# A change to a kernel

A Trainium2 kernel in raw Bass. Each change is traced through the code before it is run; then its result is given, and at the end why.

## The inputs

From the reference program:

~~~python
kernel_name = 'mk_adaln_d1_jaxref_r4_bd6188'
_drawn_inputs = setup_inputs
def setup_inputs(seed: int=0):
    np.random.seed(seed)
    _w = jnp.asarray
    def _L0_attn_setup():
        import jax, jax.numpy as jnp
        import numpy as np
        D_MODEL = 256
        N_HEADS = 16
        SEQ_LEN = 512
        BATCH = 4
        D_HEAD = D_MODEL // N_HEADS
        key = jax.random.key(seed)
        ks = jax.random.split(key, 5)
        s = 1.0 / np.sqrt(D_MODEL)
        x = jax.random.normal(ks[0], (BATCH, SEQ_LEN, D_MODEL), dtype=jnp.float32)
        W_qkv = jax.random.uniform(ks[1], (3 * D_MODEL, D_MODEL), jnp.float32, -s, s)
        b_qkv = jax.random.uniform(ks[2], (3 * D_MODEL,), jnp.float32, -s, s)
        W_o = jax.random.uniform(ks[3], (D_MODEL, D_MODEL), jnp.float32, -s, s)
        b_o = jax.random.uniform(ks[4], (D_MODEL,), jnp.float32, -s, s)
        return {'x': x, 'W_qkv': W_qkv, 'b_qkv': b_qkv, 'W_o': W_o, 'b_o': b_o}
    _L0_attn_in = _L0_attn_setup()
    def _L0_ffn_setup():
        import jax, jax.numpy as jnp
        import numpy as np
        D_MODEL, D_FF, N_EXPERTS, TOP_K = (256, 512, 8, 2)
        B, S = (2, 512)
        key = jax.random.key(seed)
        k1, k2, k3, k4 = jax.random.split(key, 4)
        scale = 0.02
        return {'x': jax.random.normal(k1, (B, S, D_MODEL), dtype=jnp.float32), 'gate_w': jax.random.normal(k2, (D_MODEL, N_EXPERTS), dtype=jnp.float32) * scale, 'w1': jax.random.normal(k3, (N_EXPERTS, D_MODEL, D_FF), dtype=jnp.float32) * scale, 'w2': jax.random.normal(k4, (N_EXPERTS, D_FF, D_MODEL), dtype=jnp.float32) * scale}
    _L0_ffn_in = _L0_ffn_setup()
    _L0_c = _w((lambda *s: np.random.randn(*s).astype(np.float32) * 0.05)(4, 256))
    _L0_wmod = _w((lambda *s: np.random.randn(*s).astype(np.float32) * 0.05)(256, 6 * 256) * 256 ** (-0.5))
    _d = {'L0_attn_x': _L0_attn_in['x'], 'L0_attn_W_qkv': _L0_attn_in['W_qkv'], 'L0_attn_b_qkv': _L0_attn_in['b_qkv'], 'L0_attn_W_o': _L0_attn_in['W_o'], 'L0_attn_b_o': _L0_attn_in['b_o'], 'L0_ffn_gate_w': _L0_ffn_in['gate_w'], 'L0_ffn_w1': _L0_ffn_in['w1'], 'L0_ffn_w2': _L0_ffn_in['w2'], 'L0_c': _L0_c, 'L0_wmod': _L0_wmod}
    _x0 = _d['L0_attn_x']
    _d['L0_attn_x'] = jax.random.normal(jax.random.fold_in(jax.random.key(seed), 1), (4, 1024, 256), dtype=_x0.dtype)
    del _x0
    return _d
def setup_inputs(seed=0):
    import zlib
    import numpy as np
    out = dict(_drawn_inputs(seed))
    spreads = {}
    factors = {'L0_attn_W_qkv': 7.467,
     'L0_attn_b_qkv': 8.0,
     'L0_attn_W_o': 5.903,
     'L0_attn_b_o': 21.513,
     'L0_ffn_gate_w': 4.912,
     'L0_ffn_w1': 4.274,
     'L0_ffn_w2': 4.233,
     'L0_c': 3.062,
     'L0_wmod': 3.011}
    for name, (base, spread) in spreads.items():
        noise = np.random.default_rng([zlib.crc32(name.encode()), seed]).standard_normal(out[name].shape)
        drawn = base * np.exp(spread * noise) if base else spread * noise
        out[name] = jnp.asarray(drawn.astype(out[name].dtype))
    for name, factor in factors.items():
        out[name] = (out[name] * factor).astype(out[name].dtype)
    return out
~~~

## The kernel

This version passes the check below. Parts that the changes do not touch are left out, as marked.

~~~python
from contextlib import ExitStack
import concourse.bass as bass
from concourse import mybir
F32 = mybir.dt.float32
FR = mybir.dt.float32r
BF16 = mybir.dt.bfloat16
I32 = mybir.dt.int32
U32 = mybir.dt.uint32
ACT = mybir.ActivationFunctionType
ALU = mybir.AluOpType
AX = mybir.AxisListType
B, T, D, H = 4, 1024, 256, 16
NT = T // 128
E, FF = 8, 512
NG = 4 * B
NEG = -1.0e30
EPS = 1e-5
NW = 24
LAG = 3
WARM = 16
SLOTS = 5
SEGS = ((0, 3), (3, 4))
NTILES = tuple(((b1 - b0) * T * 2 + E * 127) // 128 for b0, b1 in SEGS)
TILES = [(s, i) for s in range(len(SEGS)) for i in range(NTILES[s])]
NF = len(TILES)
ZEROS = [(i, a, min(a + 6, n)) for i, n in enumerate(NTILES) for a in range(0, n, 6)]
SPLIT_A, SPLIT_B = (6, 7, 0, 1, 2), (3, 4, 5)
def maxima_of(tiles):
    blocks = []
    for h in range(4):
        for q in tiles:
            blocks += [(h, q, 0, 4, False), (h, q, 4, q + 1, True)] if q >= 4 else [(h, q, 0, q + 1, True)]
    return blocks
MAXES_0 = maxima_of(range(4)) + maxima_of(range(4, 8))
MAXES_G = maxima_of(range(8))
NM0 = len(maxima_of(range(4)))
NM = len(MAXES_G)
LEAD = 31
AHEAD = (18, 7)
SCORES = [(f, j, p) for f in range(2) for j in range(4 * f + 4) for p in range(2)]
def maxima(g):
    return MAXES_G if g else MAXES_0
def ahead(g, f):
    return 0 if g else AHEAD[f]
ROWS = [(which, n, part) for which, parts in enumerate(((0, 0, 0, 1, 1, 2), (0, 1, 2, 0, 1, 0)))
        for part in range(3) for n in range(6) if parts[n] == part]
def slot_of(g):
    return (g - (NG - 3)) % 3
def is_cut(n):
    f, j, _ = SCORES[n]
    return j >= 4 * f
def schedule():
    order, at, now = [], {}, [0]
    def run(parts):
        for n, (delay, step) in enumerate(parts):
            if delay and n:
                at.setdefault(now[0] + delay, []).insert(0, [(0, step)] + parts[n + 1:])
                return
            order.append(step)
    def place(w, k, parts):
        at.setdefault(NW * w + k, []).append(parts)
    def stats(b):
        return ([(min(n, 1), ("stat", b, n)) for n in range(NT)]
                + [(1, ("rstd", 1, b, n, 2)) for n in range(3)])
    def stats0(half):
        return ([(0, ("stat", 0, 4 * half + n)) for n in range(4)]
                + [(0, ("rstd", 1, 0, n, half)) for n in range(3)])
    def ln2(b, wait=3, pace=1):
        parts, d = [], 0
        for n in range(NT):
            parts.append((d, ("stat2", b, n)))
            d = 1 if n % pace == pace - 1 else 0
        parts += [(d, ("rstd", 2, b, 0, 2)), (1, ("rstd", 2, b, 1, 2)), (1, ("rstd", 2, b, 2, 2)), (0, ("x2", b))]
        return parts + [(1 if tp else wait, ("h2", b, tp)) for tp in range(4)]
    def recip(u, wait=11):
        return [(0, ("lsum", u)), (wait, ("recip", u)), (1, ("lrec", u)), (1, ("lrep", u))]
    def logits(b, tp):
        return [(0, ("lgt", b, tp)), (1, ("lg", b, tp))]
    def route(s):
        return [(min(n, 1), ("route", s, n)) for n in range(8)]
    def gather(s, n):
        return [(0, ("gat", s, n)), (2, ("comb", s, n)), (1, ("out_st", s, n))]
    def one(*step):
        return [(0, step)]
    nw = NW
    for half in range(2):
        place(-3, 0, stats0(half) + [(0, ("mod",))] * (half == 0))
    for half in range(2):
        place(-3, 1, [(0, ("norm", 0, half))])
        if half:
            place(-3, 1, [(0, (kind, 0, which, 0)) for which in range(2) for kind in ("qk", "qk_hi", "qk_lo")])
            place(-3, 1, [(0, ("sd", 0, 0)), (0, ("rep", 0, 0))])
        place(-3, 1, [(0, ("tr", 0, k, half)) for k in range(2)])
    place(-3, 1, [(0, (kind, 0, which, 1)) for which in range(2) for kind in ("qk", "qk_hi", "qk_lo")])
    place(-3, 1, [(0, ("sd", 0, 1)), (0, ("rep", 0, 1))])
    for tp in range(4):
        place(-3, 2 + tp, one("v", 0, tp))
    for b in range(B):
        w = 4 * b - 3
        if b:
            for k, step in zip((0, 2, 3, 5, 7, 8),
                               (("norm", b, 0), ("tr", b, 0, 0), ("tr", b, 1, 0), ("norm", b, 1), ("tr", b, 0, 1), ("tr", b, 1, 1))):
                place(w, k, [(0, step)])
# ... lines 104 to 107 left out
        for tp in range(4):
# ... lines 109 to 112 left out
            place(2 * u - 3, 11 + 2 * n, [(0, ("qk", u, which, half)), (1, ("qk_hi", u, which, half)), (2, ("qk_lo", u, which, half))])
        if u:
            place(2 * u - 3, 23, one("sd", u, 2))
        if u < 2 * B - 1:
            place(2 * u + 2, 7, [(0, ("lsum", u)), (4, ("recip", u)), (1, ("lrec", u)), (2, ("lrep", u))])
            place(2 * u + 2, 17, one("div", u))
    place(0, 5, one("mod2"))
    place(0, 9, one("gates"))
    place(0, 13, one("bvo"))
    for z in range(len(ZEROS)):
        place(z // 5, 2 + 4 * (z % 5), one("zero", z))
    for b in range(B - 1):
        for tp, k in enumerate((20, 22, 23, 25)):
            place(4 * b + 4, k, one("out", b, tp))
    for b in range(B - 2):
        place(4 * b + 7, 10, ln2(b))
        for tp in range(4):
            place(4 * b + 8, 4 + 2 * tp, logits(b, tp))
    place(NG - 3, 1, ln2(B - 2, 4, 4))
    for tp in range(4):
        place(NG - 3, 11 + 2 * tp, logits(B - 2, tp))
    place(NG - 3, 20, route(0))
    for n in range(3 * NT):
        place(NG - 2, min(n + 3, nw + 1), one("scat", 0, n))
    for i in range(4):
        place(NG - 3, 4 + 4 * i, one("wload", 0, i))
        place(NG - 1, 2 + 3 * i, one("wload", 1, i))
    for g in range(NG):
        if g:
            place(g - 2, 2, one("rep", g, 2))
        for f, n in ((2, NM),) if g else ((0, NM0), (1, NM)):
            place(g, n // 2 - LEAD, [(0, ("cmax", g, f)), (3 if g else 2, ("crow", g, f))])
        if g < NG - 1:
            place(g + 1, LAG + 1, one("od", g))
        for n, (f, j, p) in enumerate(SCORES):
            if p == 1:
                place(g, n + LAG - ahead(g, f), one("pv", g, f, j))
    for t in range(-3 * nw, NG * nw + LAG + 1):
        now[0] = t
        w, k = divmod(t, nw)
        fill = []
# ... lines 154 to 156 left out
        score = (w, k) if 1 <= w < NG else None
        for f, n0, n1 in ((0, 0, 8), (1, 8, nw)):
            if n0 <= t + AHEAD[f] < n1:
                score = (0, t + AHEAD[f])
        if score:
            order.append(("score", *score, 0))
        if fill:
            order.append(fill[0])
        if score:
            order.append(("score", *score, 1))
        order += fill[1:]
        while at.get(t):
            run(at[t].pop(0))
# ... lines 170 to 175 left out
    def place(k, parts):
        at.setdefault(k, []).append(parts)
    place(0, recip(2 * B - 1, 2))
    place(6, one("div", 2 * B - 1))
    for tp in range(4):
        place(8 + tp, one("out", B - 1, tp))
    place(13, ln2(B - 1, 1, 4))
    for tp in range(4):
# ... lines 184 to 216 left out
            run(at[now[0]].pop(0))
        del at[now[0]]
    return order
def seg_tiles(s):
    return (SEGS[s][1] - SEGS[s][0]) * NT
SIGNALS = {
    "mod": {"px": 1, "mod": 2},
    "mod2": {"px": 1, "mod2": 6},
    "gates": {"px": 1, "gt": 1, "gd": 16, "gb": 16 * B},
    "stat": {"stat": 2},
    "stat2": {"stat": 2},
    "rstd": {"rstd": lambda k, b, n, h: (3, 8, 5)[n]},
    "norm": {"norm": 4},
    "tr": {"px": 1, "hT": 1},
    "v": {"px": 1, "v": 1},
    "qk": {"px": 1, "sf": 1},
    "qk_hi": {"hi": 1, "sub_d": lambda u, *_: int(u == 0), "sub_p": lambda u, *_: int(u > 0)},
    "qk_lo": {"mid": 1, "sub_d": lambda u, *_: int(u == 0), "sub_p": lambda u, *_: int(u > 0)},
    "sd": {"sd0": 32, "sd1": 32, "sd2": 32},
    "rep": {"rep_a": lambda g, half: 192 * (half == 0),
            **{f"rep{i}": (lambda g, half, i=i: 192 * (slot_of(g) == i and half > 0)) for i in range(3)}},
    "max": {"m": 1, "mx": 1},
    "cmax": {"cp": lambda g, f: 5 + (f > 0)},
    "crow": {"px": 1, "ct": 1, "cd": 16, "crow_a": lambda g, f: 16 * (f == 0), "crow": lambda g, f: 16 * (f > 0)},
    "score": {"st": 1, "exp": 1},
    "pv": {"pv": 1, "os": lambda g, f, j: int(j == 4 * f + 3)},
    "od": {"od0": lambda g: 80 * (g % 2 == 0), "od1": lambda g: 80 * (g % 2)},
# ... lines 244 to 268 left out
    "gat": {**{f"yg{i}": (lambda s, n, i=i: 32 * (n % 3 == i)) for i in range(3)},
            **{f"xr{i}": (lambda s, n, i=i: 16 * (n % 3 == i)) for i in range(3)}},
    "comb": {"comb": 4},
    "out_st": {f"o{i}": (lambda s, n, i=i: 16 * (n % 3 == i)) for i in range(3)},
}
FIRST = {"c0": 16, "gbb": 16 * B, "wm0": 16, "wm1": 16, "ld_xa": 16, "ld_x0": 16, "ld_x1": 16, "ld_x2": 16, "ld_x3": 16, "ld_w": 16, "ld_bq": 16, "ld_o": 48, "ld_gw": 16,
         "ld_io": 16, "const": 14, "neg": 1, "neg_p": 2, "cs": 1, "po0": 1}
PX_READER = {"mod": ("mod", 1), "mod2": ("mod2", 1), "gates": ("gt", 1), "tr": ("hT", 1), "v": ("v", 1), "qk": ("sf", 1),
             "crow": ("ct", 1), "bvo": ("bvo", 1), "out": ("oa", 1), "lgt": ("h2t", 1), "lg": ("lg", 1), "route": ("route", 1)}
EARLY = {("tr", 0, 0, 0): 0, ("tr", 0, 1, 0): 1, ("qk", 0, 0, 0): 3, ("qk", 0, 1, 0): 4, ("tr", 0, 0, 1): 2, ("tr", 0, 1, 1): 5,
         ("qk", 0, 0, 1): 6, ("qk", 0, 1, 1): 0, ("v", 0, 0): 3, ("v", 0, 1): 4, ("v", 0, 2): 5, ("v", 0, 3): 6}
XN_LAST = {"tr": "px", "gates": "gd", "out": "om", "lg": "px"}
class Signal:
    def __init__(self, sem):
        self.sem, self.n, self.before, self.after = sem, 0, {}, {}
class Lane:
    def __init__(self, eng):
        self.eng, self.seen = eng, {}
    def wait_ge(self, sig, value):
        if value > self.seen.get(sig, 0):
            self.eng.wait_ge(sig.sem, value)
            self.seen[sig] = value
def adaln_block(nc, x, wqkvT, b_qk, b_v, woT, b_o, gate_w, w1, w2, cT, wmod, iota, out):
    ctx = ExitStack()
    def sb(name, shape, dt=F32, c=None):
        return (c or ctx).enter_context(nc.sbuf_tensor(name, shape, dt))
    def ps(name, shape, c=None):
        return (c or ctx).enter_context(nc.psum_tensor(name, shape, F32))
    with ctx:
        ident = sb("ident", [128, 128])
        identb = sb("identb", [128, 128], BF16)
        MT = sb("MT", [128, 128], BF16)
        XB = sb("XB", [128, NT, D])
        G3 = sb("G3", [128, B, 3, D])
        SBB, CBB, GA = [G3[:, :, i, :] for i in range(3)]
        MOD = sb("MOD", [128, 12, B])
        MS = sb("MS", [128, 4, B])
        LG = sb("LG", [128, B * NT, E])
        V8 = sb("V8", [128, B * NT, 8])
        I8 = sb("I8", [128, B * NT, 8], U32)
        IF = sb("IF", [128, B * NT, 2])
        TW = sb("TW", [128, 2, B * NT])
        OH = sb("OH", [128, 2, B * NT, E], BF16)
        OM = sb("OM", [128, B * NT, E], BF16)
        CC = sb("CC", [128, 25, E])
        TI = sb("TI", [128, E], I32)
        TC = sb("TC", [128, E + 1])
        TF = sb("TF", [128, E])
        DS = sb("DS", [128, 2, B * NT], U32)
        TQ = sb("TQ", [1, 64])
        TE = sb("TE", [1, len(SEGS), 64], I32)
        IO = sb("IO", [128, 64])
        LOW = sb("LOW", [128, 128], BF16)
        ONE = sb("ONE", [128, 128], BF16)
        XN = sb("XN", [128, 4, D])
        H2 = XN[:, 0:2, :].rearrange("p a (k n) -> p (a k) n", k=2)
        BNS = sb("BNS", [128, 2, 6])
        MV = sb("MV", [128, B * NT, 2])
        RS = sb("RS", [128, B * NT])
        RT = sb("RT", [128, B * NT])
        VE = sb("VE", [128, B * NT])
        GW = sb("GW", [128, 2, E])
        att = ExitStack()
        XA = sb("XA", [128, (B - 1) * NT, D], F32, att)
        hT = sb("hT", [128, 2, T], F32, att)
        W = sb("W", [128, 2, 768], F32, att)
        SF = sb("SF", [128, 2, 512], F32, att)
        V = [sb("V0", [128, NT, H, 17], F32, att)]
        SP = sb("SP", [128, 3, 2, T], BF16, att)
        QK = sb("QK", [128, 3, 4, 2, T], BF16, att)
        PR = sb("PR", [128, SLOTS, 2, 512], F32, att)
        V.append(sb("V1", [128, NT, H, 17], F32, att))
        MK = sb("MK", [128, 512], BF16, att)
        OS = sb("OS", [128, 2, T], F32, att)
        JK = sb("JK", [128, 2, 512], BF16, att)
        MXA = sb("MXA", [128, 2, 4, 8], F32, att)
        MXF = sb("MXF", [128, 2, 4, 4], F32, att)
        CR = sb("CR", [128, 4, 8], F32, att)
        CP = sb("CP", [128, 3, 4, 8], BF16, att)
        CPH = sb("CPH", [128, 2, 3, 4, 4], BF16, att)
        CT = sb("CT", [96, 2, 128], BF16, att)
        BO = sb("BO", [128, D], F32, att)
        OP = sb("OP", [128, 2, T], F32, att)
        LP = sb("LP", [128, T], F32, att)
        LC = LP[:, 0:64]
        BVB = LP[:, 0:256].rearrange("p (c n) -> p c n", c=2)
        WO = sb("WO", [128, 2, D], F32, att)
        BQ = sb("BQ", [128, 4], F32, att)
        BV = sb("BV", [128, 2], F32, att)
        CS = sb("CS", [128, 2, B], F32, att)
        TM = sb("TM", [128, 2, D], F32, att)
        GBO = TM[:, 0, :]
# ... lines 361 to 364 left out
        XL = sb("XL", [128, 3, D], F32, ffn)
        XT = sb("XT", [128, 2, 2, 2, 128], FR, ffn)
        HS = sb("HS", [128, 2, FF], F32, ffn)
        HT = sb("HT", [128, 2, 2, 4, 128], FR, ffn)
        YO = sb("YO", [128, 4, D], F32, ffn)
# ... lines 370 to 374 left out
        YG = sb("YG", [128, 3, 2, D], F32, ffn)
        XR = sb("XR", [128, 3, D], F32, ffn)
        AC = sb("AC", [128, 3, D], F32, ffn)
        GB = sb("GB", [128, B, D], F32, ffn)
        ffn.close()
        LOWS, HIGHS = (W1L, W2L), (W1H, W2H)
        PX = ps("PX", [128, 512])
        pat = ExitStack()
        PS = [ps(f"PS{i}", [128, 512], pat) for i in range(3)]
        PM = [ps(f"PM{i}", [128, 512], pat) for i in range(3)]
        PO = ps("PO", [128, 512], pat)
        pat.close()
        pff = ExitStack()
        PXT = ps("PXT", [128, 4, 128], pff)
        PH = [ps(f"PH{i}", [128, 512], pff) for i in range(2)]
        PHT = [ps(f"PHT{i}", [128, 4, 128], pff) for i in range(2)]
        PY = [ps(f"PY{i}", [128, 512], pff) for i in range(2)]
        pff.close()
        CD = nc.dram_tensor("CD", [NG, 96, 128], BF16).ap()
        CDH = nc.dram_tensor("CDH", [2, 48, 128], BF16).ap()
        SD = nc.dram_tensor("SD", [2 * B, 3, 2, 128, T], BF16).ap()
        LD = nc.dram_tensor("LD", [2 * B, 8, T], F32).ap()
        GD = nc.dram_tensor("GD", [32, 128], F32).ap()
        X2 = nc.dram_tensor("X2", [B, T, D], F32).ap()
        XS = [nc.dram_tensor(f"XS{i}", [128 * n, D], F32).ap() for i, n in enumerate(NTILES)]
        YS = [nc.dram_tensor(f"YS{i}", [128 * n, D], F32).ap() for i, n in enumerate(NTILES)]
        LR = nc.dram_tensor("LR", [2 * B, 8, T], F32).ap()
        order = schedule()
        names = dict.fromkeys(n for by in (FIRST, *SIGNALS.values()) for n in by)
        S = {n: Signal(ctx.enter_context(nc.semaphore(f"s_{n}"))) for n in names}
# ... lines 405 to 427 left out
        def after(name, *step):
            return S[name], S[name].after[step]
        def px_free(lane, step):
            if px_before[step] is not None:
                name, add = PX_READER[px_before[step][0]]
                lane.wait_ge(S[name], S[name].before[px_before[step]] + add)
        def xn_free(lane, step):
            if xn_before[step] is not None:
                name = XN_LAST[xn_before[step][0]]
                lane.wait_ge(*after(name, *xn_before[step]))
        def bank(step):
            return (*PM, *PS, PX)[EARLY.get(step, 6)]
        def bank_free(lane, i):
            name, add = PX_READER[px_seen[i][0]]
            lane.wait_ge(S[name], S[name].before[px_seen[i]] + add)
        def sub_done(lane, key, stage):
            lane.wait_ge(*after("sub_d" if key[0] == 0 else "sub_p", stage, *key))
        def sd_done(lane, u, part, half=2):
            lane.wait_ge(*after(f"sd{part}", "sd", u, half if u else min(half, 1)))
        def xt(n0, n1):
            return XA[:, n0:n1, :] if n0 < (B - 1) * NT else XB[:, n0 - (B - 1) * NT:n1 - (B - 1) * NT, :]
        def x2_tiles(b):
            return X2[b].rearrange("(t p) d -> p t d", p=128)
        def store_wait(lane, s):
            last = {}
            for t, (seg, _) in enumerate(TILES):
                if seg == s:
                    last[t % 4] = t
            for y, t in last.items():
                lane.wait_ge(*after(f"ys{y}", "ystore", t))
        def od_wait(lane, g):
            lane.wait_ge(*after(f"od{g % 2}", "od", g))
        def sync_program(eng):
# ... lines 461 to 473 left out
            eng.dma_start(GW[:, :, :], gate_w.rearrange("(k p) n -> p k n", p=128)).then_inc(S["ld_gw"].sem, 16)
            eng.dma_start(IO[:, :], iota.partition_broadcast(128)).then_inc(S["ld_io"].sem, 16)
            for step in order:
                kind, *a = step
                if kind == "zero":
# ... lines 479 to 481 left out
                    eng.dma_start(XS[i][128 * a0:128 * a1, :].rearrange("(a p) n -> p a n", p=128),
                                  TM[:, 0:1, :].broadcast_to([128, a1 - a0, D])).then_inc(S["zero"].sem, 16)
                elif kind == "gates":
                    sp.wait_ge(*after("gt", "gates"))
                    eng.dma_start(GD, XN[0:32, 0, 0:128]).then_inc(S["gd"].sem, 16)
                    sp.wait_ge(*after("gd", "gates"))
                    for b in range(B):
                        eng.dma_start(G3[:, b, :, :].rearrange("p t (k n) -> p t k n", k=2),
                                      GD.rearrange("(t k b) n -> b t k n", k=2, b=B)[b, 0:3].partition_broadcast(128)
                                      ).then_inc(S["gb"].sem, 16)
                elif kind == "rep":
                    g, half = a
                    r, u, r0 = slot_of(g), g // 2, 64 * (g % 2)
                    sl = slice(512 * (half == 1), T - 512 * (half == 0))
                    if g >= 3:
                        sp.wait_ge(*after("st", "score", g - 3, len(SCORES) - 1, 1))
                    if g == 1:
                        sp.wait_ge(*after(f"rep{slot_of(0)}", "rep", 0, 1))
                    for which, n, part in ROWS:
                        sd_done(sp, u, part, half)
                        eng.dma_start(QK[16 * n:16 * n + 16, r, :, which, sl],
                                      SD[u, part, which, r0:r0 + 64, sl].rearrange("(h r) t -> r h t", r=16)
                                      ).then_inc(S["rep_a" if half == 0 else f"rep{r}"].sem, 16)
                elif kind == "sd":
                    u, half = a
# ... lines 507 to 523 left out
                elif kind == "od":
# ... lines 525 to 530 left out
                    else:
                        sp.wait_ge(*after("px", "mod2"))
                    for i in range(4):
                        row = 16 * ((4 * gi + i) % 8)
                        eng.dma_start(OP[row:row + 16, c, :], OS[32 * i:32 * i + 16, g % 2, :]).then_inc(S[f"od{g % 2}"].sem, 16)
                    eng.dma_start(LD[g // 2, h0:h0 + 4, :], OS[16:128:32, g % 2, :]).then_inc(S[f"od{g % 2}"].sem, 16)
                elif kind == "lsum":
# ... lines 538 to 542 left out
                    else:
                        sp.wait_ge(*after("px", "bvo"))
                    eng.dma_start(LC[:, :], LD[u].rearrange("h (a n) -> (h a) n", a=16)).then_inc(S["lsum"].sem, 16)
                elif kind == "lrec":
# ... lines 547 to 557 left out
                elif kind == "wload":
                    i, n = a
                    if i == 0:
                        sp.wait_ge(*after("px", "qk", 2 * B - 1, 1, 1))
                        sub_done(sp, (2 * B - 1, 1, 1), "qk_lo")
                        sp.wait_ge(*after("pv", "pv", NG - 5, 1, 7))
# ... lines 564 to 603 left out
        def gpsimd_program(eng):
            po = Lane(eng)
            const = S["const"].sem
            done = {n: 0 for n in ("const", "sub_p", "neg_p", "gbo", "div_p", "om", "bias", "h2", "sp_p")}
            newest = []
            def turn(name):
                if newest:
                    po.wait_ge(S[newest[0]], done[newest[0]])
                done[name] += 1
                newest[:] = [name]
# ... lines 614 to 618 left out
            turn("const")
            eng.memset(MK[:, :], 0.0).then_inc(const, 1)
            turn("const")
            eng.affine_select(out=MK[:, 384:512], in_=MK[:, 384:512], compare_op=ALU.is_ge, fill=NEG, base=0,
                              pattern=[[-1, 128]], channel_multiplier=1).then_inc(const, 1)
            turn("const")
            eng.memset(identb[:, :], 0.0).then_inc(const, 1)
            turn("const")
            eng.affine_select(out=identb[:, :], in_=identb[:, :], compare_op=ALU.not_equal, fill=1.0, base=0,
# ... lines 628 to 645 left out
            for step in order:
# ... lines 647 to 657 left out
                    turn("sub_p")
                    eng.tensor_tensor(SP[:, 2, which, sl], SF[:, ring_sf[u, which, half] % 2, :], SP[:, 1, which, sl],
                                      ALU.subtract).then_inc(S["sub_p"].sem, 1)
                elif kind == "max" and a == [0, 0]:
                    po.wait_ge(*after("m", *step))
                    for g in (1, 2):
                        turn("neg_p")
                        eng.memset(QK[96:99, slot_of(g), :, 1, :], -1.0).then_inc(S["neg_p"].sem, 1)
                elif kind == "div" and a[0] != 6:
                    u = a[0]
                    po.wait_ge(*after("lrep", "lrep", u))
                    turn("div_p")
                    eng.tensor_tensor(OP[:, u % 2, :], OP[:, u % 2, :], LP[:, :], ALU.mult).then_inc(S["div_p"].sem, 1)
                elif kind == "out":
# ... lines 672 to 674 left out
                    turn("om")
                    eng.tensor_tensor(buf, buf, GA[:, b:b + 1, :].broadcast_to([128, 2, D]), ALU.mult).then_inc(S["om"].sem, 1)
                    xs = xt(b * NT + 2 * tp, b * NT + 2 * tp + 2)
                    po.wait_ge(S["om"], S["om"].before[step] + 1)
# ... lines 679 to 681 left out
                elif kind == "bias":
                    b, tp = a
                    xs = xt(b * NT + 2 * tp, b * NT + 2 * tp + 2)
                    if tp == 0:
                        po.wait_ge(*after("gb", "gates"))
                        po.wait_ge(*after("bvo", "bvo"))
                        po.wait_ge(S["zero"], S["zero"].n)
                        turn("gbo")
                        eng.tensor_tensor(GBO, GA[:, b, :], BO[:, :], ALU.mult).then_inc(S["gbo"].sem, 1)
                    po.wait_ge(*after("norm", "norm", b, 1))
                    turn("bias")
                    eng.tensor_tensor(xs, xs, GBO.unsqueeze(1).broadcast_to([128, 2, D]), ALU.add).then_inc(S["bias"].sem, 1)
                elif kind == "h2":
                    b, tp = a
                    xs = xt(b * NT + 2 * tp, b * NT + 2 * tp + 2)
                    po.wait_ge(*after("h2a", *step))
                    turn("h2")
                    eng.tensor_tensor(xs, xs, CBB[:, b:b + 1, :].broadcast_to([128, 2, D]), ALU.mult).then_inc(S["h2"].sem, 1)
                    po.wait_ge(S["h2"], S["h2"].before[step] + 1)
                    turn("h2")
                    eng.tensor_tensor(xs, xs, SBB[:, b:b + 1, :].broadcast_to([128, 2, D]), ALU.add).then_inc(S["h2"].sem, 1)
                elif kind == "scat":
                    s, n = a
# ... lines 705 to 707 left out
                    for k in range(2):
                        eng.indirect_dma_start(
                            XS[s], bass.IndirectOffsetOnAxis(ap=DS[:, k, n:n + 1], axis=0), xt(n, n + 1)[:, 0, :], None,
                            bounds_check=128 * NTILES[s] - 1, oob_is_err=True).then_inc(S[f"scat{s}"].sem, 16)
                elif kind == "split" and a[1] == 1:
                    i = a[0]
# ... lines 714 to 719 left out
                elif kind == "gat":
# ... lines 721 to 726 left out
                    for k in range(2):
                        eng.indirect_dma_start(
                            YG[:, r, k, :], None, YS[s], bass.IndirectOffsetOnAxis(ap=DS[:, k, n:n + 1], axis=0),
                            bounds_check=128 * NTILES[s] - 1, oob_is_err=True).then_inc(S[f"yg{r}"].sem, 16)
        def scalar_program(eng):
            ac = Lane(eng)
            eng.dma_start(CS[:, :, :], cT.rearrange("(k p) b -> p k b", p=128)).then_inc(S["c0"].sem, 16)
            eng.dma_start(WM0[:, :, :], wmod.rearrange("(k p) n -> p k n", p=128)[:, :, 0:512]).then_inc(S["wm0"].sem, 16)
            eng.dma_start(W[:, :, :], wqkvT.rearrange("(k p) n -> p k n", p=128)).then_inc(S["ld_w"].sem, 16)
            ac.wait_ge(S["c0"], 16)
            eng.activation(CS[:, :, :], CS[:, :, :], ACT.Silu).then_inc(S["cs"].sem, 1)
            for step in order:
                kind, *a = step
# ... lines 740 to 772 left out
                elif kind == "qk_hi":
                    u, which, half = a
                    ac.wait_ge(*after("sf", "qk", u, which, half))
                    if u > 0:
                        sd_done(ac, u - 1, 0)
                    eng.activation(SP[:, 0, which, half * 512:(half + 1) * 512], SF[:, ring_sf[u, which, half] % 2, :],
                                   ACT.Copy).then_inc(S["hi"].sem, 1)
                elif kind == "score":
# ... lines 781 to 785 left out
                    if m // 2 >= SLOTS:
                        ac.wait_ge(S["pv"], (m // 2 - SLOTS) // 2 + 1)
                    eng.activation(PR[:, slot, i, c0:512], PS[m % 3][:, c0:512], ACT.Exp, scale=0.25).then_inc(S["exp"].sem, 1)
                elif kind == "pv":
                    g, f, j = a
                    if j == 4 * f + 3:
                        ac.wait_ge(*after("pv", *step))
                        if g >= 2:
                            od_wait(ac, g - 2)
                        eng.activation(OS[:, g % 2, 512 * f:512 * f + 512], PO[:, :], ACT.Copy).then_inc(S["os"].sem, 1)
                elif kind == "out":
                    b, tp = a
# ... lines 798 to 853 left out
        def vector_program(eng):
            dv = Lane(eng)
            def newton(ve, rs, rt, c):
                eng.tensor_tensor(rt, rs, rs, ALU.mult).then_inc(S["rstd"].sem, 1)
                dv.wait_ge(S["rstd"], c + 1)
                eng.tensor_tensor(rt, rt, ve, ALU.mult).then_inc(S["rstd"].sem, 1)
                dv.wait_ge(S["rstd"], c + 2)
                eng.tensor_scalar(rt, rt, -0.5, 1.5, ALU.mult, ALU.add).then_inc(S["rstd"].sem, 1)
                dv.wait_ge(S["rstd"], c + 3)
                eng.tensor_tensor(rs, rs, rt, ALU.mult).then_inc(S["rstd"].sem, 1)
                dv.wait_ge(S["rstd"], c + 4)
            eng.memset(QK[96:99, slot_of(0), :, 1, :], -1.0).then_inc(S["neg"].sem, 1)
            eng.memset(PO[:, :], 0.0).then_inc(S["po0"].sem, 1)
            for step in order:
                kind, *a = step
                if kind == "mod":
                    dv.wait_ge(*after("px", *step))
                    eng.tensor_copy(MOD[:, 0:4, :].rearrange("p a b -> p (a b)"), PX[:, 0:4 * B]).then_inc(S["mod"].sem, 1)
                    dv.wait_ge(S["mod"], 1)
                    eng.tensor_scalar(MOD[:, 2:4, :], MOD[:, 2:4, :], 1.0, None, ALU.add).then_inc(S["mod"].sem, 1)
                elif kind == "mod2":
                    mod2, G, sgn = S["mod2"], MOD[:, 8:12, :], MS[:, :, :]
                    dv.wait_ge(*after("px", *step))
                    eng.tensor_copy(MOD[:, 4:12, :].rearrange("p a b -> p (a b)"), PX[:, 0:8 * B]).then_inc(mod2.sem, 1)
                    dv.wait_ge(mod2, 1)
                    eng.tensor_scalar(MOD[:, 6:8, :], MOD[:, 6:8, :], 1.0, None, ALU.add).then_inc(mod2.sem, 1)
                    eng.tensor_scalar(sgn, G, 0.0, 2.0, ALU.is_ge, ALU.mult).then_inc(mod2.sem, 1)
                    dv.wait_ge(mod2, 3)
                    eng.tensor_scalar(sgn, sgn, -1.0, None, ALU.add).then_inc(mod2.sem, 1)
                    dv.wait_ge(mod2, 4)
                    eng.tensor_tensor(G, G, sgn, ALU.mult).then_inc(mod2.sem, 1)
                    dv.wait_ge(mod2, 5)
                    eng.scalar_tensor_tensor(out=G, in0=G, scalar=0.25, in1=sgn, op0=ALU.max, op1=ALU.mult).then_inc(mod2.sem, 1)
                elif kind in ("stat", "stat2"):
                    b, n = a
# ... lines 889 to 898 left out
                elif kind == "rstd":
# ... lines 900 to 902 left out
                    if n == 0:
                        dv.wait_ge(*after("stat", "stat" if turn == 1 else "stat2", b, 3 if h == 0 else NT - 1))
                        eng.tensor_scalar(ve, MV[:, sl, 1], EPS, None, ALU.add).then_inc(S["rstd"].sem, 1)
                        dv.wait_ge(S["rstd"], c + 1)
# ... lines 907 to 936 left out
                elif kind == "bvo":
                    dv.wait_ge(S["ld_o"], 48)
                    dv.wait_ge(*after("px", "mod"))
                    for c in range(2):
                        eng.tensor_copy(BVB[:, c, :], BV[:, c:c + 1].broadcast_to([128, 128])).then_inc(S["bvb"].sem, 1)
                    dv.wait_ge(*after("px", *step))
                    eng.tensor_tensor(BO[:, :], PX[:, 0:D], BO[:, :], ALU.add).then_inc(S["bvo"].sem, 1)
                elif kind == "max":
                    g, n = a
# ... lines 946 to 950 left out
                    if diag:
# ... lines 952 to 955 left out
                        eng.tensor_tensor_reduce(JK[:, jk % 2, 0:w], PM[m % 3][:, 0:w], MK[:, 512 - w:512], 1.0, -3.0e38,
                                                 ALU.add, ALU.max, MXA[:, mb, h, qt:qt + 1]).then_inc(S["mx"].sem, 1)
                    else:
                        eng.tensor_reduce(MXF[:, mb, h, qt - 4:qt - 3], PM[m % 3][:, 0:w], AX.X, ALU.max).then_inc(S["mx"].sem, 1)
                elif kind == "cmax":
                    g, f = a
# ... lines 962 to 1116 left out
        def tensor_program(eng):
            pe = Lane(eng)
            expert = {}
            def expert_of(t):
                s, i = TILES[t]
                pe.wait_ge(*after("route", "route", s, 6))
                return eng.value_load(TE[0:1, s, i:i + 1], min_val=0, max_val=E - 1)
            def products(out_, stat, high, low, v, n):
                for j, (part, wt) in enumerate(((0, high), (0, low), (1, high))):
                    for c in range(n):
                        last = eng.matmul(out_, stat[:, part, c, :], wt[:, bass.ds(v, 1), c, :].rearrange("p a n -> p (a n)"),
                                          start=(j == 0 and c == 0), stop=(j == 2 and c == n - 1))
                return last
            def mod_columns(WM, cols):
                for i, col in enumerate(cols):
                    for k in range(2):
                        last = eng.matmul(PX[:, i * B:(i + 1) * B], WM[:, k, col:col + 128], CS[:, k, :], start=(k == 0),
                                          stop=(k == 1))
                return last
# ... lines 1136 to 1138 left out
            for step in order:
                kind, *a = step
                if kind == "mod":
                    pe.wait_ge(S["cs"], 1)
                    pe.wait_ge(S["wm0"], 16)
                    mod_columns(WM0, (0, 128, 256, 384)).then_inc(S["px"].sem, 1)
# ... lines 1145 to 1148 left out
                elif kind == "gates":
                    pe.wait_ge(*after("mod2", "mod2"))
                    px_free(pe, step)
                    eng.transpose(PX[0:32, 0:128], MOD[:, 4:12, :].rearrange("p a b -> p (a b)"),
                                  ident[:, :]).then_inc(S["px"].sem, 1)
                elif kind == "tr":
# ... lines 1155 to 1158 left out
                    for j in range(4):
                        last = eng.transpose(bank(step)[:, j * 128:(j + 1) * 128], XN[:, j, k * 128:(k + 1) * 128], ident[:, :])
                    last.then_inc(S["px"].sem, 1)
                elif kind == "v":
                    b, tp = a
# ... lines 1164 to 1166 left out
                    for j in range(2):
                        n = 2 * tp + j
                        for k in range(2):
                            last = eng.matmul(bank(step)[:, j * 256:(j + 1) * 256], hT[:, k, n * 128:(n + 1) * 128], W[:, k, 512:768],
                                              start=(k == 0), stop=(k == 1))
                    last.then_inc(S["px"].sem, 1)
                elif kind == "qk":
                    u, which, half = a
                    col = which * 256 + u % 2 * 128
                    pe.wait_ge(S["ld_w"], 16)
                    pe.wait_ge(*after("hT", "tr", u // 2, 1, half))
                    px_free(pe, step)
                    eng.matmul(bank(step)[:, :], W[:, 0, col:col + 128], hT[:, 0, half * 512:(half + 1) * 512], start=True, stop=False)
                    eng.matmul(bank(step)[:, :], W[:, 1, col:col + 128], hT[:, 1, half * 512:(half + 1) * 512], start=False,
                               stop=True).then_inc(S["px"].sem, 1)
                elif kind == "max":
                    g, n = a
                    h, qt, k0, k1, _ = maxima(g)[n]
                    m, r = ring_m[step], slot_of(g)
                    if g == 0 and n < NM0:
                        pe.wait_ge(*after("rep_a", "rep", 0, 0))
                    else:
                        pe.wait_ge(*after(f"rep{r}", "rep", g, 2 if g else 1))
                    if m >= 3:
                        pe.wait_ge(S["mx"], m - 2)
                    else:
                        bank_free(pe, m)
                    eng.matmul(PM[m % 3][:, 0:128 * (k1 - k0)], QK[0:96, r, h, 0, qt * 128:(qt + 1) * 128],
                               QK[0:96, r, h, 1, k0 * 128:k1 * 128], start=True, stop=True).then_inc(S["m"].sem, 1)
                elif kind == "crow":
                    g, f = a
                    n, cp = (96, CP) if f == 2 else (48, CPH[:, f])
                    px_free(pe, step)
                    pe.wait_ge(*after("cp", "cmax", g, f))
                    eng.transpose(PX[:, :].bitcast(BF16)[0:n, 0:128], cp.rearrange("p s h q -> p (s h q)") if f < 2 else
                                  cp[:, :, :, :].rearrange("p s h q -> p (s h q)"), identb[:, :]).then_inc(S["px"].sem, 1)
                elif kind == "bvo":
                    pe.wait_ge(*after("bvb", "bvo"))
                    px_free(pe, step)
                    eng.matmul(PX[:, 0:D], BVB[:, 0, :], WO[:, 0, :], start=True, stop=False)
                    eng.matmul(PX[:, 0:D], BVB[:, 1, :], WO[:, 1, :], start=False, stop=True).then_inc(S["px"].sem, 1)
                elif kind == "score":
                    g, n, i = a
                    f, j, pair = SCORES[n]
                    c0, m, r, h = 128 * max(0, j - 4 * f), ring_s[step], slot_of(g), 2 * pair + i
                    pe.wait_ge(*after("crow", "crow", g, 2 if g else 1) if g or f else after("crow_a", "crow", 0, 0))
                    pe.wait_ge(S["neg"], 1)
                    if g > 0:
                        pe.wait_ge(S["neg_p"], 2)
                    if m >= 3:
                        pe.wait_ge(S["exp"], m - 2)
                    else:
                        bank_free(pe, 3 + m)
                    last = eng.matmul(PS[m % 3][:, c0:512], QK[0:99, r, h, 1, j * 128:(j + 1) * 128],
                                      QK[0:99, r, h, 0, 512 * f + c0:512 * f + 512], start=True, stop=True)
                    if is_cut(n):
                        pe.wait_ge(S["const"], 8)
                        last = eng.matmul(PS[m % 3][:, c0:c0 + 128], identb[:, :], MT[:, :], start=False, stop=True,
                                          skip_group_check=True)
                    last.then_inc(S["st"].sem, 1)
                elif kind == "pv":
                    g, f, j = a
# ... lines 1229 to 1235 left out
                    elif j == 0:
                        pe.wait_ge(S["po0"], 1)
                        pe.wait_ge(S["const"], 10)
                    for i in range(4):
                        last = eng.matmul(PO[32 * i:32 * i + 17, c0:512], V[g // 4 % 2][:, j, 4 * (g % 4) + i, :],
                                          PR[:, (m - 1 + i // 2) % SLOTS, i % 2, c0:512], start=(j == 0), stop=(j == 4 * f + 3),
                                          skip_group_check=True)
                    last.then_inc(S["pv"].sem, 1)
                elif kind == "out":
                    b, tp = a
# ... lines 1246 to 1248 left out
                    for j in range(2):
                        n = 2 * tp + j
                        for c in range(2):
                            last = eng.matmul(PX[:, j * 256:(j + 1) * 256], OP[:, c, n * 128:(n + 1) * 128], WO[:, c, :],
                                              start=(c == 0), stop=(c == 1))
                    last.then_inc(S["px"].sem, 1)
                elif kind == "lgt":
                    b, tp = a
# ... lines 1257 to 1259 left out
                    for i in range(4):
                        last = eng.transpose(PX[:, i * 128:(i + 1) * 128],
                                             xt(n0, n0 + 2)[:, i // 2, (i % 2) * 128:(i % 2 + 1) * 128], ident[:, :])
                    last.then_inc(S["px"].sem, 1)
                elif kind == "lg":
                    pe.wait_ge(S["ld_gw"], 16)
                    px_free(pe, step)
                    pe.wait_ge(*after("h2t", "lgt", *a))
                    for i in range(4):
                        last = eng.matmul(PX[:, (i // 2) * E:(i // 2 + 1) * E], H2[:, i, :], GW[:, i % 2, :],
                                          start=(i % 2 == 0), stop=(i % 2 == 1))
                    last.then_inc(S["px"].sem, 1)
                elif kind == "route" and a[1] == 3:
                    s = a[0]
# ... lines 1274 to 1280 left out
                    for i in range(nt):
                        last = eng.matmul(PX[:, i * E:nt * E], ONE[:, :] if i else LOW[:, :], om[:, 0:(nt - i) * E],
                                          start=(i == 0), stop=(i == nt - 1), skip_group_check=True)
                    last.then_inc(S["px"].sem, 1)
                elif kind == "turnx":
                    t = a[0]
# ... lines 1287 to 1295 left out
                elif kind == "up":
# ... lines 1297 to 1305 left out
                    if t + 1 < NF:
                        expert[t + 1] = expert_of(t + 1)
                    last.then_inc(S["fh"].sem, 1)
                elif kind == "turnh":
                    t = a[0]
# ... lines 1311 to 1313 left out
                    for c in range(4):
                        last = eng.transpose(PHT[t % 2][:, c, :], HS[:, t % 2, c * 128:(c + 1) * 128], ident[:, :])
                    last.then_inc(S["ft"].sem, 1)
                elif kind == "down":
                    t = a[0]
# ... lines 1319 to 1326 left out
        def _(eng):
            sync_program(eng)
        @block.gpsimd
        def _(eng):
            gpsimd_program(eng)
        @block.scalar
        def _(eng):
            scalar_program(eng)
        @block.vector
        def _(eng):
            vector_program(eng)
        @block.tensor
        def _(eng):
            tensor_program(eng)
def kernel(**inputs):
# ... lines 1342 to 1361 left out
    for name, a in src.items():
        a = np.ascontiguousarray(a)
        arrays[f"in_{name}"] = a
        args.append(nc.dram_tensor(f"in_{name}", a.shape, mb.dt.from_np(a.dtype), kind="ExternalInput").ap())
    args.append(nc.dram_tensor("out_0", (4, 1024, 256), mb.dt.float32, kind="ExternalOutput").ap())
# ... lines 1367 to 1370 left out
~~~

## The check

Each version is built for the chip and then run in the instruction-level simulator with its race detector on. The run must end, and the outputs must be finite and agree with the reference within bounds. A version can fail by a data race, a semaphore race, a deadlock, NaN or inf, wrong values, a read of memory that it has not written, or a refusal by the build. The simulator fills memory that was never written with NaN and refuses most reads of bytes that still belong to an earlier tile. The race detector takes semaphore waits and drains, with what follows from them, as order. Queue order serves between TensorE's matmuls and transposes, except in the row-tile case below; on another engine it does not order a compute instruction's write after an earlier compute instruction's read, whatever the distance. It also counts as data races, when nothing orders them, two engines on one PSUM bank and 32-partition quadrant, reads included; two matmuls from different row tiles of one tiling mode into one bank and quadrant; and two Pool instructions in which different Q7 cores both read or both write the same 16 partitions, the cores being counted from each operand's start partition. A wait on an engine's compute instruction covers its earlier compute instructions. Most reads of SBUF or PSUM bytes last written under another tensor's name are refused, padding included.

## Change 1, to the kernel above

~~~diff
--- before.py
+++ after.py
@@ -94,7 +94,7 @@
     place(-3, 1, [(0, (kind, 0, which, 1)) for which in range(2) for kind in ("qk", "qk_hi", "qk_lo")])
     place(-3, 1, [(0, ("sd", 0, 1)), (0, ("rep", 0, 1))])
     for tp in range(4):
-        place(-3, 2 + tp, one("v", 0, tp))
+        place(0, (-60, -60, -9, -5)[tp], one("v", 0, tp))
     for b in range(B):
         w = 4 * b - 3
         if b:
@@ -116,9 +116,9 @@
         if u < 2 * B - 1:
             place(2 * u + 2, 7, [(0, ("lsum", u)), (4, ("recip", u)), (1, ("lrec", u)), (2, ("lrep", u))])
             place(2 * u + 2, 17, one("div", u))
-    place(0, 5, one("mod2"))
-    place(0, 9, one("gates"))
-    place(0, 13, one("bvo"))
+    place(0, 18, one("mod2"))
+    place(0, 20, one("gates"))
+    place(0, 22, one("bvo"))
     for z in range(len(ZEROS)):
         place(z // 5, 2 + 4 * (z % 5), one("zero", z))
     for b in range(B - 1):
@@ -138,10 +138,12 @@
         place(NG - 3, 4 + 4 * i, one("wload", 0, i))
         place(NG - 1, 2 + 3 * i, one("wload", 1, i))
     for g in range(NG):
-        if g:
+        if g > 1:
             place(g - 2, 2, one("rep", g, 2))
         for f, n in ((2, NM),) if g else ((0, NM0), (1, NM)):
             place(g, n // 2 - LEAD, [(0, ("cmax", g, f)), (3 if g else 2, ("crow", g, f))])
+        if g == 0:
+            place(0, NM0 // 2 - LEAD + 3, one("rep", 1, 2))
         if g < NG - 1:
             place(g + 1, LAG + 1, one("od", g))
         for n, (f, j, p) in enumerate(SCORES):
@@ -160,6 +162,8 @@
                 score = (0, t + AHEAD[f])
         if score:
             order.append(("score", *score, 0))
+        elif fill and t < -AHEAD[0]:
+            order.append(("warm", t))
         if fill:
             order.append(fill[0])
         if score:
@@ -220,6 +224,7 @@
 def seg_tiles(s):
     return (SEGS[s][1] - SEGS[s][0]) * NT
 SIGNALS = {
+    "warm": {},
     "mod": {"px": 1, "mod": 2},
     "mod2": {"px": 1, "mod2": 6},
     "gates": {"px": 1, "gt": 1, "gd": 16, "gb": 16 * B},
@@ -234,7 +239,7 @@
     "qk_lo": {"mid": 1, "sub_d": lambda u, *_: int(u == 0), "sub_p": lambda u, *_: int(u > 0)},
     "sd": {"sd0": 32, "sd1": 32, "sd2": 32},
     "rep": {"rep_a": lambda g, half: 192 * (half == 0),
-            **{f"rep{i}": (lambda g, half, i=i: 192 * (slot_of(g) == i and half > 0)) for i in range(3)}},
+            **{f"rep{i}": (lambda g, half, i=i: (208 if g >= 3 else 192) * (slot_of(g) == i and half > 0)) for i in range(3)}},
     "max": {"m": 1, "mx": 1},
     "cmax": {"cp": lambda g, f: 5 + (f > 0)},
     "crow": {"px": 1, "ct": 1, "cd": 16, "crow_a": lambda g, f: 16 * (f == 0), "crow": lambda g, f: 16 * (f > 0)},
@@ -272,11 +277,11 @@
     "out_st": {f"o{i}": (lambda s, n, i=i: 16 * (n % 3 == i)) for i in range(3)},
 }
 FIRST = {"c0": 16, "gbb": 16 * B, "wm0": 16, "wm1": 16, "ld_xa": 16, "ld_x0": 16, "ld_x1": 16, "ld_x2": 16, "ld_x3": 16, "ld_w": 16, "ld_bq": 16, "ld_o": 48, "ld_gw": 16,
-         "ld_io": 16, "const": 14, "neg": 1, "neg_p": 2, "cs": 1, "po0": 1}
+         "ld_io": 16, "const": 14, "neg": 3, "neg_p": 4, "cs": 1, "po0": 1}
 PX_READER = {"mod": ("mod", 1), "mod2": ("mod2", 1), "gates": ("gt", 1), "tr": ("hT", 1), "v": ("v", 1), "qk": ("sf", 1),
              "crow": ("ct", 1), "bvo": ("bvo", 1), "out": ("oa", 1), "lgt": ("h2t", 1), "lg": ("lg", 1), "route": ("route", 1)}
 EARLY = {("tr", 0, 0, 0): 0, ("tr", 0, 1, 0): 1, ("qk", 0, 0, 0): 3, ("qk", 0, 1, 0): 4, ("tr", 0, 0, 1): 2, ("tr", 0, 1, 1): 5,
-         ("qk", 0, 0, 1): 6, ("qk", 0, 1, 1): 0, ("v", 0, 0): 3, ("v", 0, 1): 4, ("v", 0, 2): 5, ("v", 0, 3): 6}
+         ("qk", 0, 0, 1): 6, ("qk", 0, 1, 1): 0, ("v", 0, 0): 3, ("v", 0, 1): 4, ("v", 0, 2): 6, ("v", 0, 3): 6}
 XN_LAST = {"tr": "px", "gates": "gd", "out": "om", "lg": "px"}
 class Signal:
     def __init__(self, sem):
@@ -345,6 +350,7 @@
         MXF = sb("MXF", [128, 2, 4, 4], F32, att)
         CR = sb("CR", [128, 4, 8], F32, att)
         CP = sb("CP", [128, 3, 4, 8], BF16, att)
+        ZR = sb("ZR", [3, T], BF16, att)
         CPH = sb("CPH", [128, 2, 3, 4, 4], BF16, att)
         CT = sb("CT", [96, 2, 128], BF16, att)
         BO = sb("BO", [128, D], F32, att)
@@ -497,6 +503,10 @@
                         sp.wait_ge(*after("st", "score", g - 3, len(SCORES) - 1, 1))
                     if g == 1:
                         sp.wait_ge(*after(f"rep{slot_of(0)}", "rep", 0, 1))
+                    if g >= 3:
+                        sp.wait_ge(S["neg"], 3)
+                        eng.dma_start(QK[96:99, r, :, 0, :], ZR[:, :].unsqueeze(1).broadcast_to([3, 4, T])
+                                      ).then_inc(S[f"rep{r}"].sem, 16)
                     for which, n, part in ROWS:
                         sd_done(sp, u, part, half)
                         eng.dma_start(QK[16 * n:16 * n + 16, r, :, which, sl],
@@ -661,8 +671,9 @@
                 elif kind == "max" and a == [0, 0]:
                     po.wait_ge(*after("m", *step))
                     for g in (1, 2):
-                        turn("neg_p")
-                        eng.memset(QK[96:99, slot_of(g), :, 1, :], -1.0).then_inc(S["neg_p"].sem, 1)
+                        for which, value in ((0, 0.0), (1, -1.0)):
+                            turn("neg_p")
+                            eng.memset(QK[96:128, slot_of(g), :, which, :], value).then_inc(S["neg_p"].sem, 1)
                 elif kind == "div" and a[0] != 6:
                     u = a[0]
                     po.wait_ge(*after("lrep", "lrep", u))
@@ -862,7 +873,9 @@
                 dv.wait_ge(S["rstd"], c + 3)
                 eng.tensor_tensor(rs, rs, rt, ALU.mult).then_inc(S["rstd"].sem, 1)
                 dv.wait_ge(S["rstd"], c + 4)
-            eng.memset(QK[96:99, slot_of(0), :, 1, :], -1.0).then_inc(S["neg"].sem, 1)
+            eng.memset(QK[96:128, slot_of(0), :, 0, :], 0.0).then_inc(S["neg"].sem, 1)
+            eng.memset(QK[96:128, slot_of(0), :, 1, :], -1.0).then_inc(S["neg"].sem, 1)
+            eng.memset(ZR[:, :], 0.0).then_inc(S["neg"].sem, 1)
             eng.memset(PO[:, :], 0.0).then_inc(S["po0"].sem, 1)
             for step in order:
                 kind, *a = step
@@ -1179,6 +1192,10 @@
                     eng.matmul(bank(step)[:, :], W[:, 0, col:col + 128], hT[:, 0, half * 512:(half + 1) * 512], start=True, stop=False)
                     eng.matmul(bank(step)[:, :], W[:, 1, col:col + 128], hT[:, 1, half * 512:(half + 1) * 512], start=False,
                                stop=True).then_inc(S["px"].sem, 1)
+                elif kind == "warm":
+                    pe.wait_ge(S["po0"], 1)
+                    for n in range(2):
+                        eng.matmul(PO[:, 0:384], identb[:, :], MK[:, 0:384], start=True, stop=True)
                 elif kind == "max":
                     g, n = a
                     h, qt, k0, k1, _ = maxima(g)[n]
@@ -1187,12 +1204,15 @@
                         pe.wait_ge(*after("rep_a", "rep", 0, 0))
                     else:
                         pe.wait_ge(*after(f"rep{r}", "rep", g, 2 if g else 1))
+                    pe.wait_ge(S["neg"], 2)
+                    if g > 0:
+                        pe.wait_ge(S["neg_p"], 4)
                     if m >= 3:
                         pe.wait_ge(S["mx"], m - 2)
                     else:
                         bank_free(pe, m)
-                    eng.matmul(PM[m % 3][:, 0:128 * (k1 - k0)], QK[0:96, r, h, 0, qt * 128:(qt + 1) * 128],
-                               QK[0:96, r, h, 1, k0 * 128:k1 * 128], start=True, stop=True).then_inc(S["m"].sem, 1)
+                    eng.matmul(PM[m % 3][:, 0:128 * (k1 - k0)], QK[:, r, h, 0, qt * 128:(qt + 1) * 128],
+                               QK[:, r, h, 1, k0 * 128:k1 * 128], start=True, stop=True).then_inc(S["m"].sem, 1)
                 elif kind == "crow":
                     g, f = a
                     n, cp = (96, CP) if f == 2 else (48, CPH[:, f])
@@ -1210,15 +1230,12 @@
                     f, j, pair = SCORES[n]
                     c0, m, r, h = 128 * max(0, j - 4 * f), ring_s[step], slot_of(g), 2 * pair + i
                     pe.wait_ge(*after("crow", "crow", g, 2 if g else 1) if g or f else after("crow_a", "crow", 0, 0))
-                    pe.wait_ge(S["neg"], 1)
-                    if g > 0:
-                        pe.wait_ge(S["neg_p"], 2)
                     if m >= 3:
                         pe.wait_ge(S["exp"], m - 2)
                     else:
                         bank_free(pe, 3 + m)
-                    last = eng.matmul(PS[m % 3][:, c0:512], QK[0:99, r, h, 1, j * 128:(j + 1) * 128],
-                                      QK[0:99, r, h, 0, 512 * f + c0:512 * f + 512], start=True, stop=True)
+                    last = eng.matmul(PS[m % 3][:, c0:512], QK[:, r, h, 1, j * 128:(j + 1) * 128],
+                                      QK[:, r, h, 0, 512 * f + c0:512 * f + 512], start=True, stop=True)
                     if is_cut(n):
                         pe.wait_ge(S["const"], 8)
                         last = eng.matmul(PS[m % 3][:, c0:c0 + 128], identb[:, :], MT[:, :], start=False, stop=True,
~~~

### Trace

1. Hunks in order.
- `v` of batch 0 moves from t = -70..-67 to t = -60, -60, -9, -5 (V0, hT, PSUM banks).
- `mod2`, `gates`, `bvo` move to t = 18, 20, 22 (PX, XN, LP, OP).
- `rep` of g=1 moves to `NM0 // 2 - LEAD + 3`.
- New `warm` steps write PO from `identb` and `MK`.
- `SIGNALS` gains an empty `warm`; `rep{i}` becomes 208 for g >= 3.
- `neg` becomes 3, `neg_p` 4; `("v", 0, 2)` goes to bank 6.
- New `ZR` [3, T] bf16 in `att`.
- A ZR DMA into `QK[96:99, r, :, 0, :]`; wider Pool and Vector memsets on `QK[96:128]`.
- Max and score products contract over 128 rows; max takes the `neg` waits that score loses.

2. Slots: NG = 16, so `slot_of(0)` = -13 % 3 = 2, g=1 gives 0, g=2 gives 1, g=3 gives 2. Are rows 96..127 of every slot written before a 128-row read? Slot 2: two Vector memsets (which 0 and 1, 4 heads, all T), neg 1 and 2; max waits `S["neg"], 2`. Slots 0 and 1: four Pool memsets; max with g > 0 waits `neg_p` 4. Rows 0..95 come from `rep`: 12 copies of 16 rows. Every byte has a writer under the name QK.

3. Arithmetic. Rows 99..127 hold q = 0 and k = -1, so they add zero. In max, rows 96..98 of q must be 0. For g = 0, 1, 2 the memset supplies that. For g >= 3 the crow of g-3 left maxima there, and the ZR copy restores zero. In score, rows 96..98 hold the crow parts against -1, as before. Values agree.

4. Does crow overwrite zeros that a max still needs? For g = 0, MAXES_0 runs 16 blocks on query tiles 0..3, then tiles 4..7. Crow (0,0) carries 3*4*4 = 48 rows of 128 queries, that is tiles 0..3; the remaining maxima read q columns from 512 up. The exact destination line is left out, but score f=1 waits the other crow. For g > 0 the crow transpose stands after all maxima on PE. Its `px` covers those reads, and the crow chain follows it.

5. Score lost its `neg` and `neg_p` waits. Score waits for crow of its g; that crow's transpose is behind the maxima on PE, which waited `neg` 2 and `neg_p` 4. The same PE queue has therefore already waited. Closed.

6. ZR copy. Who orders it? SP first waits `st` of the last score of g-3. That covers the score and max reads of the slot, and the older crow write, since score waited for crow. ZR's own write is neg 3, and SP waits `S["neg"], 3`. Count: 13 copies times 16 = 208, matching `(208 if g >= 3 else 192)`. Max of g waits the full total, so no partial count is used. Shapes: destination [3, 4, T], source [3, 1, T] broadcast to [3, 4, T].

7. Pool memsets. Rows 96:128 start at 96, so cores counted from the start partition differ from those of a 128-partition memset. `turn("neg_p")` waits the preceding Pool instruction each time; four passes give 4. The Trainium skill's GPSIMD page says consecutive Pool instructions need such a semaphore wait, and it is there. They start after `m` of max (0,0), at t = -31.

8. `rep` of g=1: NM0 = 16, so t = 8 - 31 + 3 = -20. Maxima for g=1 are 24 slots of two, from t = -7 to t = 16. The rep is in time, and its only waits are rep of g=0 and sd of u=0, both earlier in SP order.

9. `warm`: fill starts near t = -31 and the condition stops at t < -18, so about 13 warms. Each writes PO[:, 0:384], bank-private, after `po0`. The product is identity times zeros, since `affine_select` touches only MK columns 384:512. PO rows 17..31 of each quadrant stay zero; pv with j = 0 has `start=True` over all 512 columns, clearing its own quadrant's bits. PE order covers warm before pv, all on full row tiles. Are `identb` and `MK` ordered before the first warm? Counting consts: score's const 8 follows MT, so ident is 1-2, MK 3-4, identb 5-6. Warm itself waits no const. The lines before the PE loop are left out. Crow (0,0), at t = -21 before any score, also reads `identb` with no own const wait, so an earlier wait must exist somewhere; whether it stands before t = -31 is not visible. An open risk.

10. `v`. Banks: v(0,0) and v(0,1) use PS0 and PS1 at -60; the first score is at -18 and `bank_free` waits px_seen of 3, 4, 5. Bank 5's last user is now tr(0,1,1), whose reader is `hT`. v(0,2) and v(0,3) go to PX, free of the score ring. Pv f=0 uses j 0..3, first at t = 1 + 3 - 18 = -14: tiles from v(0,0), v(0,1). Pv f=1 j=4 is n=17, t = 13, after -9 and -5. If pv waited for all of V at j = 0, PE would stop at -14 ahead of its own v(0,3). That wait line is left out; a wait by j closes it.

11. hT overwritten too early? tr(1,0,0) comes at t = 26 on PE, behind v(0,3) at -5; the hT copy needs that transpose's `px`, which covers v's reads. Closed.

12. `mod2`, `gates`, `bvo`. od(0) is at t = 28 and waits `px` of mod2; lsum waits `px` of bvo and first runs in window 2. gates writes XN at t = 20, norm(1,0) is at 24 behind it, and tr of batch 0 is long before. All these waits name earlier steps, so no cycle shows. Bias already waits for every `zero`, the last at window 2, later than 22.

13. Space. The printed non-att tensors come to about 34,420 bytes, att before the change to 172,472. ZR adds 2048, total about 208,940, plus under 300 bytes of padding from small tensors. The limit is about 208 KiB, so it fits unless the four left-out lines after GBO allocate. Buffers behind CP move by 2 KiB, so the ffn overlays meet other tails; ZR's last read is the rep of g=15 in window 13, which maxima of g=15 wait for.

14. Weighing. No printed line shows a fault. The riskiest new access is the 128-row max read of a reused slot; `sp.wait_ge(*after("st", ...))`, the ZR copy and the 208 count close it. What remains are two left-out waits: const before warm (a race if missing) and V inside pv (a deadlock if it asks for the last tile). Both moves fit the shape of the surrounding code, so a pass is the forecast.

Verdict before the run: it passes the check (chance of passing: 75 in 100).

### Result

The version passed the check. It also gave the right result on a Trainium2 chip.

## Why change 1 passed

A near version failed with a data race:

~~~text
PsumBankConflict: PSUM bank conflict (core 0): Activation READ(PO) and the earlier PE WRITE(PO) both use PSUM bank 7, partitions 0-31, and nothing orders them: the earlier instruction is PE instruction #201 and engine Activation is only synchronized with PE instructions through #199.
Prior Instruction I-9257 :  PE Matmult out=[dt.float32@PO_set:[[512, 128], [1, 384]]] in=[dt.bfloat16@MK_set:[[512, 128], [1, 384]], dt.bfloat16@identb_set:[[128, 128], [1, 128]]] start_tensor_calc=True stop_tensor_calc=True tile_size=(128, 128) tile_position=(0, 0) 
[cut]
~~~

From that version to this one:

~~~diff
--- before.py
+++ after.py
@@ -95,5 +95,5 @@
     place(-3, 1, [(0, ("sd", 0, 1)), (0, ("rep", 0, 1))])
     for tp in range(4):
-        place(-3, 2 + tp, one("v", 0, tp))
+        place(0, (-60, -60, -9, -5)[tp], one("v", 0, tp))
     for b in range(B):
         w = 4 * b - 3
@@ -163,5 +163,5 @@
         if score:
             order.append(("score", *score, 0))
-        elif fill and t < 0:
+        elif fill and t < -AHEAD[0]:
             order.append(("warm", t))
         if fill:
@@ -282,5 +282,5 @@
              "crow": ("ct", 1), "bvo": ("bvo", 1), "out": ("oa", 1), "lgt": ("h2t", 1), "lg": ("lg", 1), "route": ("route", 1)}
 EARLY = {("tr", 0, 0, 0): 0, ("tr", 0, 1, 0): 1, ("qk", 0, 0, 0): 3, ("qk", 0, 1, 0): 4, ("tr", 0, 0, 1): 2, ("tr", 0, 1, 1): 5,
-         ("qk", 0, 0, 1): 6, ("qk", 0, 1, 1): 0, ("v", 0, 0): 3, ("v", 0, 1): 4, ("v", 0, 2): 5, ("v", 0, 3): 6}
+         ("qk", 0, 0, 1): 6, ("qk", 0, 1, 1): 0, ("v", 0, 0): 3, ("v", 0, 1): 4, ("v", 0, 2): 6, ("v", 0, 3): 6}
 XN_LAST = {"tr": "px", "gates": "gd", "out": "om", "lg": "px"}
 class Signal:
~~~

The easiest place to break is PO, which `warm` shares with the first `pv` group. Here `elif fill and t < -AHEAD[0]` stops `warm` at t = -19. `pv` of g=0, f=0 comes at t = -14, -12, -10 and -8, and the scalar engine then reads `PO[:, :]` into OS after waiting for the last `pv`. Every `warm` therefore precedes those `pv` steps on the tensor queue, and the `pv` wait covers them.

The near version used `t < 0`. Scores of f=0 fill only t = -18..-11, so `warm` returned from t = -10 on. The pair at t = -7 falls right behind the last `pv`; it is likely the writer in the message, since Activation was synchronized through #199 and the Matmult of `MK` and `identb` is #201. `warm` increments nothing, and the scalar engine waited only through the last `pv`, so nothing orders this pair against the read.

The rule is in the message and on the PSUM page: two engines on one bank and quadrant must be ordered, and a collision is a hardware error. The same warms at t = -10 to -8 would also, by the PSUM page's `first_mm` rule, overwrite columns 0..383 of the open partial sum.

The 128-row reads hold by the `neg` and `neg_p` waits and the ZR copy.

The trace in hindsight. The forecast was right. Step 9 decided it, with "the condition stops at t < -18" and "PE order covers warm before pv"; 13 warms is right. It did not follow the Activation read of PO, and step 14 ranked the QK read as riskiest instead.

Step 7 is false in "consecutive Pool instructions need such a semaphore wait": the page asks it of an instruction reading partitions that a different core wrote, and these memsets read nothing.

The recounts hold: 208, t = -20 for `rep`, t = 13 for j = 4, and 208,940 bytes.

Two doubts about waits rested on left-out lines: `const` before `warm` (step 9, whose const numbering was partly guessed) and V inside `pv` (step 10). The pass settles both for the simulator; the chip run only gave the right result.

To carry over. When dummy matmuls without an increment write an accumulator bank, check that their last issue comes before the first real group there, and that every other engine's read of the bank waits on a later tensor instruction.
